# A change to a kernel

A Trainium2 kernel in raw Bass. Each change is traced through the code before it is run; then its result is given, and at the end why.

## The inputs

From the reference program:

~~~python
kernel_name = 'mk_flamingo_gated_d4_seqx_r8_0c566b'
~~~

The reference program's inputs, by name, type and shape:

~~~text
x: float32 [4, 512, 128]
ctx_1024: float32 [4, 32, 128]
mask_1x1xSxS2_ik0: int32 [1, 1, 512, 32]
g_xattn: float32 [4]
g_ffn: float32 [4]
L0_xattn_Wq: float32 [128, 128]
L0_xattn_bq: float32 [128]
L0_xattn_Aq: float32 [8, 128]
L0_xattn_Bq: float32 [128, 8]
L0_xattn_Wk: float32 [128, 128]
L0_xattn_bk: float32 [128]
L0_xattn_Ak: float32 [8, 128]
L0_xattn_Bk: float32 [128, 8]
L0_xattn_Wv: float32 [128, 128]
L0_xattn_bv: float32 [128]
L0_xattn_Av: float32 [8, 128]
L0_xattn_Bv: float32 [128, 8]
L0_xattn_Wo: float32 [128, 128]
L0_xattn_bo: float32 [128]
L0_xattn_Ao: float32 [8, 128]
L0_xattn_Bo: float32 [128, 8]
L0_ffn_gate_w: float32 [32, 128]
L0_ffn_gate_bias: float32 [32]
L0_ffn_expert_gate: float32 [32, 64, 128]
L0_ffn_expert_up: float32 [32, 64, 128]
L0_ffn_expert_down: float32 [32, 128, 64]
L0_ffn_shared_gate: float32 [128, 128]
L0_ffn_shared_up: float32 [128, 128]
L0_ffn_shared_down: float32 [128, 128]
L1_xattn_Wq: float32 [128, 128]
L1_xattn_bq: float32 [128]
L1_xattn_Wk: float32 [128, 128]
L1_xattn_bk: float32 [128]
L1_xattn_Wv: float32 [128, 128]
L1_xattn_bv: float32 [128]
L1_xattn_Wo: float32 [128, 128]
L1_xattn_bo: float32 [128]
L1_ffn_router_w: float32 [8, 128]
L1_ffn_w_fc: float32 [8, 128, 512]
L1_ffn_b_fc: float32 [8, 512]
L1_ffn_w_proj: float32 [8, 512, 128]
L1_ffn_b_proj: float32 [8, 128]
L2_xattn_weight: float32 [128, 128]
L2_xattn_kp_w: float32 [128, 128]
L2_xattn_kp_b: float32 [128]
L2_ffn_gate_w: bfloat16 [32, 128]
L2_ffn_bias: float32 [32]
L2_ffn_W1: bfloat16 [32, 128, 64]
L2_ffn_W3: bfloat16 [32, 128, 64]
L2_ffn_W2: bfloat16 [32, 64, 128]
L2_ffn_sw1: bfloat16 [64, 128]
L2_ffn_sw3: bfloat16 [64, 128]
L2_ffn_sw2: bfloat16 [128, 64]
L3_xattn_Wk: float32 [128, 128]
L3_xattn_Wv: float32 [128, 128]
L3_xattn_bv: float32 [128]
L3_xattn_Wq: float32 [128, 128]
L3_xattn_bq: float32 [128]
L3_xattn_Wo: float32 [128, 128]
L3_xattn_bo: float32 [128]
L3_ffn_router_w: float32 [128, 16]
L3_ffn_expert_bias: float32 [16]
L3_ffn_shared_w1: float32 [1, 128, 512]
L3_ffn_shared_w2: float32 [1, 128, 512]
L3_ffn_shared_w3: float32 [1, 512, 128]
L3_ffn_routed_w1: float32 [16, 128, 128]
L3_ffn_routed_w2: float32 [16, 128, 128]
L3_ffn_routed_w3: float32 [16, 128, 128]
~~~

## The kernel

This version passes the check below. Parts that the changes do not touch are left out, as marked.

~~~python
from contextlib import ExitStack
import concourse.bass as bass
import numpy as np
from concourse import mybir
F32 = mybir.dt.float32
F32R = mybir.dt.float32r
BF16 = mybir.dt.bfloat16
I32 = mybir.dt.int32
ALU = mybir.AluOpType
ACT = mybir.ActivationFunctionType
AX = mybir.AxisListType.X
B, S, D = 4, 512, 128
TB = S // 128
# ... lines 14 to 23 left out
NC = [r + s for r, s in zip(ROUTED, SHARED)]
CB = [B * sum(NC[:l]) for l in range(5)]
# ... lines 26 to 28 left out
FWD_RE_E, FWD_IM_E, FWD_RE_O, FWD_IM_O, W_IM_E, W_RE_E2, INV_RE_E, INV_IM_E, INV_RE_O, INV_IM_O = 0, 2, 4, 6, 8, 9, 10, 12, 14, 16
N_DFT = 18
C_ALL = C_DFT + N_DFT * 128
def constants():
# ... lines 33 to 42 left out
    for blk in range(2):
        n = (i + 128 * blk)[:, None]
        even, odd = 2 * np.pi * n * (2 * h) / 512, 2 * np.pi * n * (2 * h + 1) / 512
# ... lines 46 to 60 left out
    def link(self, ins):
        self.n += 1
        ins.then_inc(self.sem, 1)
        self.eng.wait_ge(self.sem, self.n)
def build(nc, a, out, stages=8):
    with ExitStack() as ctx:
        def sb(name, shape, dt=F32):
            return ctx.enter_context(nc.sbuf_tensor(name, shape, dt))
        def sem(name):
            return ctx.enter_context(nc.semaphore(name))
        psum = ctx.enter_context(nc.psum_tensor("psum", [128, 8, 512], F32))
        bank = [psum[:, i, :] for i in range(8)]
        G, U, W, ACC, T = bank[0:2], bank[2:4], bank[4:6], bank[6], bank[7]
# ... lines 74 to 76 left out
        dft = const[:, C_DFT:].rearrange("p (m h) -> p m h", m=N_DFT)
# ... lines 78 to 87 left out
        xn = sb("xn", [128, B * TB, D])
        xt = sb("xt", [128, 2, S])
# ... lines 90 to 96 left out
        hb = sb("hb", [128, 4, 512])
# ... lines 98 to 100 left out
        wk = sb("wk", [128, 6, 512])
        g_all = sb("g_all", [128, 8])
        tg = sb("tg", [128, 8])
# ... lines 104 to 114 left out
        kmod = sb("kmod", [128, B])
        ctx_mean = sb("ctx_mean", [128, B])
        w2conv = sb("w2conv", [128, 128])
# ... lines 118 to 127 left out
        tgn = sb("tgn", [128, 1])
# ... lines 129 to 166 left out
        v1 = xn[:, 2 * TB:, :].rearrange("p (a k) d -> p a (k d)", a=2)
        w3t = wk[:, 5, 0:384].rearrange("p (m d) -> p m d", m=3)
        ctxt = hb[:, 0, 0:128]
        kv3 = hb[:, 1, 0:256].rearrange("p (m c) -> p m c", m=2)
        ctx_nat = hb[:, 2, 0:128]
# ... lines 172 to 178 stand in the diff
        brow = xn[0:9, 13, :]
        small_bf = xn[:, 14:16, :].rearrange("p a b -> p (a b)").bitcast(BF16)
        sw_bf = small_bf[:, 0:384].rearrange("p (m d) -> p m d", m=3)
        gw2_bf = small_bf[0:32, 384:512]
        bproj = wk[0:24, 5, 384:512]
# ... lines 184 to 190 left out
        def cols4(t):
            return t[:, :].rearrange("p (k c) -> p k c", k=4)
# ... lines 193 to 236 left out
        def quad(r):
            if r < NQ0 - 1:
                return QL0[r][1], QL0[r][2], 0
            if r == NQ0 - 1:
# ... lines 241 to 249 stand in the diff
        def x_num(s, b):
            return UPDATES.index((s, b)) + 1
# ... lines 252 to 258 stand in the diff
            l = max(n for n in range(4) if CB[n] <= k)
            on_dve = min(max(k + 1 - CB[1], 0), B * NC[1]) // 4
            if low_on(l, (k - CB[l]) % NC[l]) == "dve":
# ... lines 262 to 270 left out
        NORM_AT, OUT_AT, XN_AT, ADD_AT, XHI_AT, XLO_AT, SCORE_AT = 0, 2, 3, 3, 5, 6, 8
        ROUTE_AT = [(8, 9, 10, 11, 12, 13, 13), (16, 16, 16, 17, 18, 19, 20), (8, 8, 8, 9, 10, 11, 12), (8, 8, 8, 9, 10, 11, 12)]
        COUNT_AT = 10
        WEIGH_AT = [14, 21, 14, 13]
# ... lines 275 to 286 stand in the diff
        def split_round(l, b, c):
            if l == 3 or c % 4 != 1 or c > 14:
# ... lines 289 to 293 left out
        def _(sp):
# ... lines 295 to 305 left out
            for r in range(NQ):
                if r == QBASE[2]:
                    sp.wait_ge(q["x_done"], x_num(2, 3))
                    sp.dma_start(dft, a["consts"][:, C_DFT:].rearrange("p (m h) -> p m h", m=N_DFT)).then_inc(d_dft, 16)
# ... lines 310 to 358 left out
        def _(pool):
# ... lines 360 to 372 left out
            def rsqrt(s, b):
                pool.wait_ge(q["veps_set"], norm_num(s, b))
                pool.tensor_tensor(rstd[:, :], veps[:, :], neghalf[:, :], ALU.pow).then_inc(q["rstd_set"], 1)
# ... lines 376 to 409 left out
            def router_exp(b, k):
                pool.wait_ge(q["rsm_sub"], b + 1)
# ... lines 412 to 414 left out
            def count2(b):
                pool.wait_ge(q["m_done"], b + 1)
                m_ = selm[:, :, 0:32]
                if b >= 1:
                    pool.tensor_copy(run[:, 0, :], run[:, TB, :]).then_inc(q["pool"], 1)
                for t in range(TB):
                    if b or t:
                        pool.wait_ge(q["pool"], 5 * b + t)
                    pool.tensor_tensor(run[:, t + 1, :], run[:, t, :], m_[:, t, :], ALU.add).then_inc(q["pool"], 1)
                pool.wait_ge(q["pool"], 5 * b + TB)
                pool.tensor_copy(run_bf[:, :, :], run[:, 0:TB, :]).then_inc(q["cum_need"], 1)
            def prob1(i):
                pool.wait_ge(q["s_rec"], i + 1)
                p = wk[:, i % 4, :].rearrange("p (h t) -> p h t", h=HEADS)
                pool.tensor_tensor(p, p, sm1[:, i % 2, :].unsqueeze(2).broadcast_to([128, HEADS, KEYS]),
                                   ALU.mult).then_inc(q["s_prob"], 1)
            for s in range(stages):
                l = s // 2
                if s == 2:
                    pool.wait_ge(q["x_done"], 8)
                    kbd(0)
                    vbd(0)
                    for i in range(16):
# ... lines 438 to 443 left out
                        if k == 2 and b + 1 < B:
                            vbd(b + 1)
# ... lines 446 to 463 stand in the diff
                    pool.tensor_copy(wa_hi[:, 48:51, :], sw_t[:, :, :]).then_inc(q["shared2"], 1)
                for b in range(B):
                    for c in range(NC[l]):
# ... lines 467 to 469 left out
                        if n is not None:
                            if c == NORM_AT:
                                rsqrt(6, n)
                            if c == ADD3_AT:
# ... lines 474 to 487 stand in the diff
        @block.scalar
        def _(act):
# ... lines 490 to 494 left out
            act.activation(tg[:, :], g_all[:, :], ACT.Tanh).then_inc(q["act"], 1)
            act.wait_ge(q["prep_sb"], 9)
            act.activation(rw_hi[:, :], rw[:, :], ACT.Copy).then_inc(q["prep_act"], 1)
            def weights0(r):
                act.wait_ge(q["l0w_ps"], r + 1)
                slot, n, _ = quad(r)
                act.activation(wa_hi[:, slot:slot + n, :], cols4(T)[:, 0:n, :], ACT.Copy).then_inc(q["l0w_hi"], 1)
            def xf(s, b):
                act.wait_ge(q["xt_ps"], tnum(s, b))
                act.activation(xt[:, 0 if s == 2 else b % 2, :], T[:, :], ACT.Copy).then_inc(q["T_free"], 1)
            def softmax_exp(l, b):
# ... lines 506 to 508 left out
                act.activation(wk[:, 2 + b % 2, 0:n], wk[:, b % 2, 0:n], ACT.Exp).then_inc(q["s_exp"], 1)
            def prob_t(l, b):
# ... lines 511 to 513 left out
                act.activation(wk[0:KEYS, 4 + b % 2, :], T[0:KEYS, :], ACT.Copy).then_inc(q["T_free"], 1)
            def exp1(i):
                act.wait_ge(q["s_sub"], i + 1)
                act.activation(wk[:, i % 4, :], wk[:, i % 4, :], ACT.Exp).then_inc(q["s_exp"], 1)
            def prob_t1(i):
# ... lines 519 to 521 left out
                act.activation(wk[:, 4 + i % 2, :], W[i % 2][:, :], ACT.Copy).then_inc(q["p_sb"], 1)
# ... lines 523 to 532 left out
            def pre_x(l, b):
                s = 2 * l + 1
                act.wait_ge(q["xt_ps"], tnum(s, b))
                act.activation(xt_hi[:, b % 2, :], T[:, :], ACT.Copy).then_inc(q["xhi_done"], 1)
            def pre_score(l, b):
                act.wait_ge(q["logits_ps"], fnum(l, b))
                E = N_EXP[l]
                src = T[:, 0:TB * E].rearrange("p (k e) -> p k e", k=TB)
                if l == 1:
                    act.wait_ge(q["rsm_sub"], b + 1)
                    act.activation(rt[:, :, 0:E], rt[:, :, 0:E], ACT.Exp).then_inc(q["score_done"], 1)
                    return
                act.activation(rt[:, :, 0:E], src, ACT.Tanh, scale=0.5).then_inc(q["score_done"], 1)
            def pre_comb(l, b):
                rows = 3 * N_EXP[l]
                act.wait_ge(q["combt_ps"], fnum(l, b))
                act.activation(comb_t[0:rows, b % 2, :], T[:, :].bitcast(BF16)[0:rows, 0:S], ACT.Copy).then_inc(q["combt_done"], 1)
# ... lines 550 to 577 left out
            def project_out(b, j):
# ... lines 579 to 585 left out
                ins.then_inc(q["T_free"], 1)
# ... lines 587 to 597 left out
            for s in range(stages):
                l = s // 2
                if s == 0:
# ... lines 601 to 604 left out
                    for i in range(16):
# ... lines 606 to 614 left out
                                project_out(i // 4 + 1, i % 4 - 1)
                        if stages > 1:
                            if i == 13:
# ... lines 618 to 624 stand in the diff
                    value1(0)
                    exp1(0)
                    for i in range(16):
# ... lines 628 to 637 left out
                                value1(b + 1)
                        if stages > 3:
                            if i == 12:
# ... lines 641 to 653 stand in the diff
                            if c == OUT_AT and b >= 1:
                                out_t(l, b - 1)
                            k = b * NC[l] + c
# ... lines 657 to 673 left out
                            elif b + 1 < B:
                                if c == XHI_AT:
                                    pre_x(l, b + 1)
                                if c == SCORE_AT and l != 1:
                                    pre_score(l, b + 1)
                                if c == COMBT_AT[l]:
# ... lines 680 to 686 stand in the diff
                                i = spectrum_at(c, 4)
                                if i is not None:
                                    act.wait_ge(q["w_ps"], i + 1)
                                    act.activation(wk[:, i, :], T[:, :], ACT.Copy).then_inc(q["w_sb"], 1)
                                    act.wait_ge(q["w_sb"], i + 1)
                                    act.sem_inc(q["T_free"], 1)
# ... lines 693 to 698 left out
        def _(pe):
            t_uses = [0]
            def use_t():
                if t_uses[0]:
                    pe.wait_ge(q["T_free"], t_uses[0])
                t_uses[0] += 1
            def mm(o, l, r, start, stop):
                return pe.matmul(o, l, r, start=start, stop=stop, skip_group_check=True)
# ... lines 707 to 764 left out
            def xt_in(s, b):
                pe.wait_ge(q["ln_done"], norm_num(s, b))
                use_t()
                for k in range(TB):
                    last = pe.transpose(T[:, 128 * k:128 * k + 128], xn[:, xn_rows(s, b) + k, :], ident)
                last.then_inc(q["xt_ps"], 1)
# ... lines 771 to 778 left out
            def probs_t(b):
                pe.wait_ge(q["s_prob"], softmax_num(3, b) + 1)
                use_t()
                for k in range(TB):
                    last = pe.transpose(T[0:KEYS, 128 * k:128 * k + 128], wk[:, 2 + b % 2, KEYS * k:KEYS * k + KEYS], ident)
                last.then_inc(q["p_ps"], 1)
            def values(b):
                use_t()
# ... lines 787 to 792 stand in the diff
                q1_base[b] = t_uses[0]
            def value1(b):
                pe.wait_ge(q["vbd_done"], b + 1)
                use_t()
# ... lines 797 to 801 left out
            def scores1(i):
                b, k = divmod(i, TB)
                if k == 0:
                    pe.wait_ge(q["T_free"], q1_base[b])
# ... lines 806 to 819 left out
            def values1(i):
                b, k = divmod(i, TB)
                pe.wait_ge(q["p_sb"], i + 1)
                if k == 0:
                    pe.wait_ge(q["T_free"], v1_base[b])
                if k == 0 and b >= 1:
                    pe.wait_ge(q["x_done"], x_num(2, b - 1))
# ... lines 827 to 831 left out
            def logits(l, b):
                pe.wait_ge(q["xlo_done"], fnum(l, b))
                use_t()
                E, off = N_EXP[l], (0, 32, 40, 72)[l]
                for k in range(TB):
                    o = T[:, E * k:E * k + E]
                    hi, lo = (t[:, b % 2, 128 * k:128 * k + 128] for t in (xt_hi, xt_lo))
                    rh, rl = rw_hi[:, off:off + E], rw_lo[:, off:off + E]
                    mm(o, lo, rl, True, False)
                    mm(o, lo, rh, False, False)
                    mm(o, hi, rl, False, False)
                    last = mm(o, hi, rh, False, True)
                last.then_inc(q["logits_ps"], 1)
            def running(b):
                pe.wait_ge(q["cum_need"], b + 1)
                use_t()
                o = T[:, 0:128].rearrange("p (k e) -> p k e", k=TB)
                mm(o, tri_bf[:, :], sel_bf[:, :, :], True, False)
                mm(o, ones_bf[:, :], run_bf[:, :, :], False, True).then_inc(q["cum_ps"], 1)
            def comb_in(l, b):
                rows = 3 * N_EXP[l]
                pe.wait_ge(q["comb_done"], fnum(l, b))
                use_t()
                for k in range(TB):
                    last = pe.transpose(T[:, :].bitcast(BF16)[0:rows, 128 * k:128 * k + 128], chl[:, k, 0:rows], ident_bf[:, :])
                last.then_inc(q["combt_ps"], 1)
            def gu(l, b, c):
# ... lines 859 to 861 left out
                hi, lo = xt_hi[:, b % 2, :], xt_lo[:, b % 2, :]
# ... lines 863 to 867 left out
                if l == 1:
                    if k - CB[1] >= 4:
                        pe.wait_ge(q["sg_done"], k - 3)
                    product(bank[k % 4][:, :], gs).then_inc(q["g_done"], 1)
                    if c % 4 == 0:
                        e = k // 4
                        if k - CB[1] >= 8:
                            pe.wait_ge(q["h_done"], k - 4)
                        if c == 0:
                            pe.wait_ge(q["combt_done"], fnum(l, b))
# ... lines 878 to 888 stand in the diff
                if c < ROUTED[l]:
                    if N_EXP[l] == 32:
                        pick = pair_sel[:, 2 * c:2 * c + 2, :].rearrange("p e i -> p (e i)")
                    else:
                        pick = sel16[:, c:c + 1].broadcast_to([48, 128])
                    last = mm(W[k % 2][:, :], pick, comb_t[0:3 * N_EXP[l], b % 2, :], True, True)
                last.then_inc(q["u_done"], 1)
            def down(l, b, c):
                k = knum(l, b, c)
# ... lines 898 to 904 stand in the diff
                    if l == 1:
                        for j in range(3):
# ... lines 907 to 931 left out
            def scores0(i):
                b, k = divmod(i, TB)
                pe.wait_ge(q["T_free"], ready0[(b, 1)])
# ... lines 935 to 948 left out
            def values0(i):
# ... lines 950 to 952 left out
                pe.wait_ge(q["T_free"], ready0[(b, 2)])
# ... lines 954 to 959 left out
            for s in range(stages):
                l = s // 2
                if s == 0:
# ... lines 963 to 966 left out
                    for i in range(16):
# ... lines 968 to 979 left out
                        if stages > 1:
                            if i == 13:
                                xt_in(1, 0)
# ... lines 983 to 989 stand in the diff
                    value1(0)
                    scores1(0)
                    scores1(1)
                    for i in range(16):
# ... lines 994 to 1006 left out
                        if stages > 3:
                            if i == 12:
                                xt_in(3, 0)
# ... lines 1010 to 1026 stand in the diff
                            xt_in(s, b)
                        elif part == 1:
                            logits(l, b)
                        elif part == 2 and l == 2:
# ... lines 1031 to 1038 stand in the diff
                    for c in range(AHEAD):
                        gu(l, 0, c)
                    for b in range(B):
                        for c in range(NC[l]):
# ... lines 1043 to 1049 left out
                            if n is not None:
# ... lines 1051 to 1062 left out
                                if c == 15 and l == 3:
                                    comb_in(3, n)
                            elif b + 1 < B:
                                for at, p in ((PE_XN, 0), (PE_LOGITS, 1), (PE_RUN, 2), (PE_COMB[l], 3)):
                                    if c == at:
# ... lines 1068 to 1074 stand in the diff
                                    for j in range(B):
                                        last = pe.transpose(T[:, 128 * j:128 * j + 128], xt[:, 0, 128 * j:128 * j + 128], ident)
                                    last.then_inc(q["dwt_ps"], 1)
                                i = spectrum_at(c, 0)
                                if i is not None:
# ... lines 1080 to 1082 left out
                                    mm(T[:, :], dft[:, m, :], wk[:, 5, :], True, True).then_inc(q["w_ps"], 1)
                    out_back(l, B - 1)
        @block.vector
        def _(dve):
# ... lines 1087 to 1089 left out
            def norm(s, b):
                moments(s, b)
                scale_rows(s, b)
            def moments(s, b):
                if norm_num(s, b) > 1:
                    dve.wait_ge(q["ln_done"], norm_num(s, b) - 1)
                if s == 0:
                    dve.wait_ge(d_x[b], 16)
                else:
                    dve.wait_ge(q["x_done"], x_num(s - 1, b))
                for k in range(TB):
                    last = dve.bn_stats(stats[:, k, :], x[:, TB * b + k, :])
                link(last)
                for k in range(TB):
                    last = dve.bn_aggr(mv[:, k, :], stats[:, k, :])
                link(last)
                dve.tensor_scalar(veps[:, :], mv[:, :, 1], EPS, None, ALU.add).then_inc(q["veps_set"], 1)
            def scale_rows(s, b):
                dve.wait_ge(q["rstd_set"], norm_num(s, b))
                before = [n for n in NORMS[:NORMS.index((s, b))] if xn_rows(*n) == xn_rows(s, b)][-1:]
                if before and before[0][0] != 4:
                    dve.wait_ge(q["xt_ps"], tnum(*before[0]))
                for k in range(TB):
                    last = dve.tensor_scalar(xn[:, xn_rows(s, b) + k, :], x[:, TB * b + k, :], mv[:, k, 0:1], rstd[:, k:k + 1],
                                             ALU.subtract, ALU.mult)
                last.then_inc(q["ln_done"], 1)
# ... lines 1116 to 1126 left out
                dve.sem_inc(q["T_free"], 1)
# ... lines 1128 to 1145 left out
            def sums1(i):
# ... lines 1147 to 1151 left out
                dve.tensor_scalar(sm1[:, i % 2, :], sm[:, :], anykeep[:, i % TB:i % TB + 1], None, ALU.mult).then_inc(q["s_rec"], 1)
                dve.wait_ge(q["s_rec"], i + 1)
            def update(s, b, src, scale):
                dve.scalar_tensor_tensor(x[:, TB * b:TB * b + TB, :], cols4(src), scale, x[:, TB * b:TB * b + TB, :],
                                         ALU.mult, ALU.add).then_inc(q["x_done"], 1)
            def lo_x(l, b):
                dve.wait_ge(q["xhi_done"], fnum(l, b))
                dve.tensor_tensor(xt_lo[:, b % 2, :], T[:, :], xt_hi[:, b % 2, :].bitcast(F32), ALU.subtract).then_inc(q["xlo_done"], 1)
                dve.wait_ge(q["xlo_done"], fnum(l, b))
                dve.sem_inc(q["T_free"], 1)
# ... lines 1162 to 1178 left out
            def route_shift(l, b):
                if l == 1:
                    E = N_EXP[l]
                    s_ = rt[:, :, 0:E]
                    dve.wait_ge(q["logits_ps"], fnum(l, b))
# ... lines 1184 to 1189 stand in the diff
            def route_scores(l, b):
                E = N_EXP[l]
                s_ = rt[:, :, 0:E]
                c_ = ch[:, :, 0:E]
                if fnum(l, b) > 1:
# ... lines 1195 to 1201 stand in the diff
                    s_ = c_
                else:
                    dve.wait_ge(q["score_done"], fnum(l, b))
                    dve.sem_inc(q["T_free"], 1)
                    off = {0: 0, 2: 32, 3: 64}[l]
                    link(dve.tensor_scalar(s_, s_, 0.5, 0.5, ALU.mult, ALU.add))
                    link(dve.tensor_tensor(c_, s_, rb[:, off:off + E].unsqueeze(1).broadcast_to([128, TB, E]), ALU.add))
# ... lines 1209 to 1237 left out
            def route_top(l, b):
                top_values(ch, N_EXP[l], TOP_K[l])
            def route_mark(l, b):
                top_mark(ch, N_EXP[l], TOP_K[l], mr)
            def route_chosen(l, b):
                E = N_EXP[l]
                s_ = (ch if l == 1 else rt)[:, :, 0:E]
                m_ = selm[:, :, 0:E]
                last = dve.tensor_scalar(m_, mr[:, :, 0:E], TAKEN / 2, None, ALU.is_gt)
                link(last)
                if l == 2:
                    dve.tensor_copy(sel_bf[:, :, :], m_).then_inc(q["m_done"], 1)
                w_ = wsel[:, :, 0:E]
                link(dve.tensor_tensor(w_, m_, s_, ALU.mult))
            def route_weigh(l, b):
                E = N_EXP[l]
                w_ = wsel[:, :, 0:E]
                if l != 3:
                    link(dve.tensor_reduce(wsum[:, :], w_, AX, ALU.add))
                    if l == 0:
                        link(dve.tensor_scalar(wsum[:, :], wsum[:, :], 1e-20, None, ALU.add))
                    if l == 2:
                        link(dve.tensor_scalar(wsum[:, :], wsum[:, :], 1e-12, None, ALU.max))
                    link(dve.reciprocal(wrec[:, :], wsum[:, :]))
                    if l == 0:
                        link(dve.tensor_scalar(wrec[:, :], wrec[:, :], 2.5, None, ALU.mult))
                    link(dve.tensor_tensor(w_, w_, wrec[:, :].unsqueeze(2).broadcast_to([128, TB, E]), ALU.mult))
            def route_end(l, b):
                E = N_EXP[l]
                m_, w_ = selm[:, :, 0:E], wsel[:, :, 0:E]
                if l == 2:
# ... lines 1269 to 1271 left out
                    dve.sem_inc(q["T_free"], 1)
# ... lines 1273 to 1280 left out
            def combt_free(l, b):
                dve.wait_ge(q["combt_done"], fnum(l, b))
                dve.sem_inc(q["T_free"], 1)
            def mult(l, b, c):
                k = knum(l, b, c)
                h = hb[:, k % 4, :]
                dve.wait_ge(q["sg_done"], k + 1)
                if l == 1:
                    dve.wait_ge(q["u_done"], UB[1] + (k - CB[1]) // 4 + 1)
                    dve.tensor_tensor(h, h, W[(k // 4) % 2][:, :], ALU.mult).then_inc(q["h_done"], 1)
                    return
                dve.wait_ge(q["u_done"], UB[l] + k - CB[l] + 1)
                if c < ROUTED[l]:
                    link(dve.tensor_tensor(h, h, U[k % 2][:, :], ALU.mult))
                    dve.tensor_tensor(h, h, W[k % 2][:, :], ALU.mult).then_inc(q["h_done"], 1)
                else:
                    dve.tensor_tensor(h, h, U[k % 2][:, :], ALU.mult).then_inc(q["h_done"], 1)
            def low(l, b, c):
                k = knum(l, b, c)
# ... lines 1300 to 1305 stand in the diff
                dve.tensor_tensor(wa_lo[:, slot:slot + n, :], cols4(T)[:, 0:n, :], wa_hi[:, slot:slot + n, :].bitcast(F32),
                                  ALU.subtract).then_inc(q["l0w_lo"], 1)
                dve.wait_ge(q["l0w_lo"], r + 1)
                dve.sem_inc(q["T_free"], 1)
                dve.sem_inc(q["stage_used"], 1)
# ... lines 1311 to 1319 left out
            def update0(i):
# ... lines 1321 to 1325 left out
                dve.scalar_tensor_tensor(x[:, i, :], ACC[:, 0:128], sm[:, 0:1], x[:, i, :],
                                         ALU.mult, ALU.add).then_inc(q["z_up"], 1)
                if i % TB == TB - 1:
                    dve.wait_ge(q["z_up"], i + 1)
                    dve.sem_inc(q["x_done"], 1)
# ... lines 1331 to 1335 left out
            dve.tensor_copy(lora_bt[:, :, :], cols4(bank[3])[0:R]).then_inc(ps, 1)
            norm(0, 0)
            dve.wait_ge(q["prep_ps"], 3)
            dve.scalar_tensor_tensor(w0, cols4(bank[6]), 2.0, w0t, ALU.mult, ALU.add).then_inc(ps, 1)
            norm(0, 1)
            dve.wait_ge(q["prep_ps"], 5)
            dve.tensor_copy(w1t, cols4(bank[1])).then_inc(ps, 1)
# ... lines 1343 to 1387 left out
            for s in range(stages):
                l = s // 2
                if s == 0:
# ... lines 1391 to 1411 left out
                    if stages > 1:
                        route_pairs(0, 0)
                        route_groups(0, 0)
                        route_top(0, 0)
                        route_mark(0, 0)
# ... lines 1417 to 1423 stand in the diff
                    for i in range(16):
                        b, k = divmod(i, TB)
# ... lines 1426 to 1437 left out
                        if stages > 3:
# ... lines 1439 to 1444 left out
                            if i == 15:
                                route_scores(1, 0)
                                route_top(1, 0)
                                route_mark(1, 0)
                                route_chosen(1, 0)
                                route_weigh(1, 0)
# ... lines 1451 to 1497 stand in the diff
                            if (b or c) and low_on(l, (c - 1) % NC[l]) == "dve":
                                low(l, *divmod(b * NC[l] + c - 1, NC[l]))
                            if c == ADD_AT and b >= 1:
                                dve.wait_ge(q["outt_ps"], fnum(l, b - 1))
                                update(s, b - 1, T, tg[:, 4 + l:5 + l])
                                dve.wait_ge(q["x_done"], x_num(s, b - 1))
                                dve.sem_inc(q["T_free"], 1)
                            n = next3(l, b)
                            if n is not None:
# ... lines 1507 to 1514 left out
                                if c == ADD3_AT:
                                    dve.wait_ge(q["pv_ps"], softmax_num(3, n) + 1)
                                    update(6, n, T, tg[:, 3:4])
                                    dve.wait_ge(q["x_done"], x_num(6, n))
                                    dve.sem_inc(q["T_free"], 1)
# ... lines 1520 to 1536 left out
                            elif b + 1 < B:
# ... lines 1538 to 1545 left out
                                for part, at in zip((route_scores, route_pairs, route_groups, route_top, route_mark, route_chosen, route_weigh), ROUTE_AT[l]):
                                    if c == at:
                                        part(l, b + 1)
                                if c == WEIGH_AT[l]:
# ... lines 1550 to 1566 stand in the diff
                    update(s, B - 1, T, tg[:, 4 + l:5 + l])
                    dve.wait_ge(q["x_done"], x_num(s, B - 1))
                    dve.sem_inc(q["T_free"], 1)
# ... lines 1570 to 1595 left out
~~~

## The check

Each version is built for the chip and then run in the instruction-level simulator with its race detector on. The run must end, and the outputs must be finite and agree with the reference within bounds. A version can fail by a data race, a semaphore race, a deadlock, NaN or inf, wrong values, a read of memory that it has not written, or a refusal by the build. The simulator fills memory that was never written with NaN and refuses most reads of bytes that still belong to an earlier tile.

## Change 1, to the kernel above

~~~diff
--- before.py
+++ after.py
@@ -172,7 +172,8 @@
         kpw_nat = hb[:, 3, 0:128]
         sw_nat = hb[:, 2, 128:512].rearrange("p (m d) -> p m d", m=3)
         rw = hb[:, 3, 128:216]
-        xn4 = xn[:, :, :].rearrange("p (m k) d -> p m (k d)", m=4)
+        freq, halves = xn[:, 2 * TB:3 * TB, :], xn[:, 3 * TB:4 * TB, :]
+        prod2 = wk[:, 5, :].rearrange("p (m d) -> p m d", m=4)
         lora_a, lora_bt = [wk[0:R, i, :].rearrange("p (m d) -> p m d", m=4) for i in (3, 4)]
         lora_b = xn[:, 8, 0:4 * R].rearrange("p (m r) -> p m r", m=4)
         rw_nat, bfc_nat = xn[0:32, 9:12, :], xn[0:32, 12, :]
@@ -241,9 +242,10 @@
                 return 48, 3, 0
             layer = 1 if r < QBASE[2] else 2 if r < QBASE[3] else 3
             return QN[layer][r - QBASE[layer]][1:] + (layer,)
-        NORMS = [(s, b) for s in range(6) for b in range(B)] + [(s, b) for b in range(B) for s in (6, 7)]
-        UPDATES = [(s, b) for s in range(5) for b in range(B)] + [(5, 0), (5, 1), (5, 2), (6, 0), (5, 3),
-                   (6, 1), (7, 0), (6, 2), (7, 1), (6, 3), (7, 2), (7, 3)]
+        NORMS = [(s, b) for s in range(3) for b in range(B)] + [(3, 0), (3, 1), (3, 2), (4, 0), (3, 3), (4, 1), (4, 2),
+                 (5, 0), (5, 1), (4, 3), (5, 2), (5, 3)] + [(s, b) for b in range(B) for s in (6, 7)]
+        UPDATES = [(s, b) for s in range(3) for b in range(B)] + [(3, 0), (4, 0), (3, 1), (4, 1), (3, 2), (4, 2), (3, 3),
+                   (4, 3), (5, 0), (5, 1), (5, 2), (6, 0), (5, 3), (6, 1), (7, 0), (6, 2), (7, 1), (6, 3), (7, 2), (7, 3)]
         X_ORDER = [n for n in NORMS if n[0] != 4]
         def norm_num(s, b):
             return NORMS.index((s, b)) + 1
@@ -252,7 +254,7 @@
         def tnum(s, b):
             return X_ORDER.index((s, b)) + 1
         def xn_rows(s, b):
-            return TB * (b if s == 4 else b % 2)
+            return TB * (2 if s == 4 else b % 2)
         def low_on(l, c):
             return "dve" if l == 1 and c % 4 == 3 else "pool"
         def wait_low(eng, k):
@@ -275,12 +277,19 @@
         COMBT_AT = [16, 23, 16, 15]
         PE_BACK, PE_XN, PE_LOGITS, PE_RUN = 0, 2, 5, 11
         PE_COMB = [13, 19, 13, 12]
-        NORM2_AT, XN2_AT, NORM3_AT, XN3_AT = 4, 7, 9, 12
+        NORM2_AT, XN2_AT = 4, 7
         AHEAD = 3
-        TAP_AT, PE_TAP, TAPW_AT, PE_SPEC = 6, 5, 9, 8
+        TAP_AT, PE_TAP, TAPW_AT, PE_SPEC = 7, 7, 11, 8
         ADD3_AT = 9
         def next3(l, b):
             return b + 1 if l == 3 and b + 1 < B else 0 if l == 2 and b + 1 == B else None
+        def fft_steps(l, b):
+            if l == 1 and b >= 1:
+                return b - 1, (9, 11, 9, 13, 12, 16)
+            if l == 2 and b == 0:
+                return 3, (6, 8, 7, 11, 9, 13)
+            return None, (None,) * 6
+        PRE5 = (17, 19, 17, 20, 21, 19, 22, 23, 24, 25, 28, 27, 30)
         def spectrum_at(c, lag):
             i, odd = divmod(c - lag - PE_SPEC, 2)
             return i if 0 <= i < 5 and not odd else None
@@ -446,18 +455,14 @@
                         if i == 11:
                             rsqrt(s + 1, 0)
                     continue
-                if s == 6:
+                if s in (4, 6):
                     continue
                 if s % 2 == 0:
-                    for b in range(3 if s == 4 else 2, B):
+                    for b in range(2, B):
                         rsqrt(s, b)
                     if s == 0:
                         rsqrt(1, 0)
                     continue
-                if l == 2:
-                    rsqrt(s, 0)
-                if l == 2:
-                    count2(0)
                 if s == 3:
                     pool.wait_ge(q["x_done"], 8)
                     pool.wait_ge(q["prep_sb"], 10)
@@ -474,14 +479,23 @@
                                 rsqrt(7, n)
                         elif b + 1 < B and c == NORM_AT:
                             rsqrt(s, b + 1)
+                        n, at = fft_steps(l, b)
+                        if n is not None and c == at[0]:
+                            rsqrt(4, n)
+                        if l == 1 and b + 1 == B:
+                            if c == PRE5[0]:
+                                rsqrt(5, 0)
+                            if c == PRE5[8]:
+                                count2(0)
                         if l == 1 and b + 1 < B and c in range(SCORE_AT, SCORE_AT + 8, 2):
                             router_exp(b + 1, (c - SCORE_AT) // 2)
                         if l == 2 and b + 1 < B and c == COUNT_AT:
                             count2(b + 1)
-                        if b + 1 == B and l < 2:
-                            for j, at in enumerate((NORM_AT, NORM2_AT, NORM3_AT)):
-                                if c == at and (j < 2 or s == 3):
-                                    rsqrt(s + 1, j)
+                        if l == 0 and b + 1 == B:
+                            if c == NORM_AT:
+                                rsqrt(2, 0)
+                            if c == NORM2_AT:
+                                rsqrt(2, 1)
                         r = split_round(l, b, c)
                         if r is not None:
                             split_low(r)
@@ -618,7 +632,7 @@
                                 pre_x(0, 0)
                             if i == 15:
                                 pre_score(0, 0)
-                elif s == 6:
+                elif s in (4, 6):
                     continue
                 elif s == 2:
                     query1(0)
@@ -641,13 +655,9 @@
                                 pre_x(1, 0)
                             if i == 15:
                                 pre_score(1, 0)
-                elif s == 4:
-                    pass
                 else:
-                    if l == 2:
-                        pre_x(l, 0)
-                        pre_score(l, 0)
-                    pre_comb(l, 0)
+                    if l != 2:
+                        pre_comb(l, 0)
                     for b in range(B):
                         for c in range(NC[l]):
                             unit(l, b, c)
@@ -680,7 +690,14 @@
                                     pre_comb(l, b + 1)
                             elif s == 1 and c == XHI_AT:
                                 xf(s + 1, 0)
-                            elif s == 3:
+                            if l == 1 and b + 1 == B:
+                                if c == PRE5[3]:
+                                    pre_x(2, 0)
+                                if c == PRE5[6]:
+                                    pre_score(2, 0)
+                                if c == PRE5[12]:
+                                    pre_comb(2, 0)
+                            if l == 1 and b == 0:
                                 if c == TAPW_AT:
                                     act.wait_ge(q["dwt_ps"], 1)
                                     act.activation(wk[:, 5, :], T[:, :], ACT.Copy).then_inc(q["T_free"], 1)
@@ -787,6 +804,23 @@
                 for k in range(TB):
                     last = mm(T[:, 128 * k:128 * k + 128], wk[0:KEYS, 4 + b % 2, 128 * k:128 * k + 128], v3[:, b, :], True, True)
                 last.then_inc(q["pv_ps"], 1)
+            def transform(n):
+                pe.wait_ge(q["fft_in"], n + 1)
+                use_t()
+                for i, (m, j) in enumerate(((FWD_RE_E, 0), (FWD_IM_E, 0), (FWD_RE_O, 2), (FWD_IM_O, 2))):
+                    o = T[:, 128 * i:128 * i + 128]
+                    mm(o, dft[:, m, :], halves[:, j, :], True, False)
+                    last = mm(o, dft[:, m + 1, :], halves[:, j + 1, :], False, True)
+                last.then_inc(q["fft_ps"], 1)
+            def inverse(n):
+                pe.wait_ge(q["prod_done"], n + 1)
+                use_t()
+                for i, (re, im, j) in enumerate(((INV_RE_E, INV_IM_E, 0), (INV_RE_E + 1, INV_IM_E + 1, 0),
+                                                 (INV_RE_O, INV_IM_O, 2), (INV_RE_O + 1, INV_IM_O + 1, 2))):
+                    o = T[:, 128 * i:128 * i + 128]
+                    mm(o, dft[:, re, :], freq[:, j, :], True, False)
+                    last = mm(o, dft[:, im, :], freq[:, j + 1, :], False, True)
+                last.then_inc(q["inv_ps"], 1)
             def query1(b):
                 use_t()
                 mm(T[:, :], wq1[:, :], xt[:, 0, :], True, True).then_inc(q["q1_ps"], 1)
@@ -878,11 +912,11 @@
                         mm(W[e % 2][:, :], sel8[:, c // 4:c // 4 + 1].broadcast_to([24, 128]),
                            comb_t[0:24, b % 2, :], True, True).then_inc(q["u_done"], 1)
                     return
-                if k - CB[l] >= 2 or l == 3:
-                    pe.wait_ge(q["sg_done"], k - 1)
+                if k - CB[l] >= 2 or l >= 2:
+                    pe.wait_ge(q["sg_done"], max(k - 1, CB[2]) if l == 2 else k - 1)
                 product(G[k % 2][:, :], gs).then_inc(q["g_done"], 1)
-                if k - CB[l] >= 2 or l == 3:
-                    pe.wait_ge(q["h_done"], k - 1)
+                if k - CB[l] >= 2 or l >= 2:
+                    pe.wait_ge(q["h_done"], max(k - 1, CB[2]) if l == 2 else k - 1)
                 last = product(U[k % 2][:, :], us)
                 if c == 0:
                     pe.wait_ge(q["combt_done"], fnum(l, b))
@@ -898,7 +932,7 @@
                 s = slots(l, c)[2]
                 wh, wl = (wa_hi, wa_lo) if l in (0, 2) else (wb_hi, wb_lo)
                 if c == 0:
-                    if b or l == 3:
+                    if b or l >= 2:
                         pe.wait_ge(q["outt_done"], fnum(l, b) - 1)
                     else:
                         pe.wait_ge(q["x_done"], x_num(2 * l, B - 1))
@@ -983,7 +1017,7 @@
                             if i == 14:
                                 logits(0, 0)
                     values0(15)
-                elif s == 6:
+                elif s in (4, 6):
                     continue
                 elif s == 2:
                     query1(0)
@@ -1010,17 +1044,6 @@
                             if i == 13:
                                 logits(1, 0)
                     values1(15)
-                elif s == 4:
-                    pe.wait_ge(q["fft_in"], 1)
-                    for i, (m, lo) in enumerate(((FWD_RE_E, 0), (FWD_IM_E, 0), (FWD_RE_O, 2), (FWD_IM_O, 2))):
-                        mm(bank[i][:, :], dft[:, m, :], hb[:, lo, :], True, False)
-                        mm(bank[i][:, :], dft[:, m + 1, :], hb[:, lo + 1, :], False, True).then_inc(q["fft_ps"], 1)
-                    yo = [xn4[:, 0, :], xn4[:, 2, :], hb[:, 0, :], hb[:, 2, :]]
-                    for i, (bk, mr_, mi_, re, im) in enumerate(((4, INV_RE_E, INV_IM_E, yo[0], yo[1]), (5, INV_RE_E + 1, INV_IM_E + 1, yo[0], yo[1]),
-                                                               (6, INV_RE_O, INV_IM_O, yo[2], yo[3]), (7, INV_RE_O + 1, INV_IM_O + 1, yo[2], yo[3]))):
-                        pe.wait_ge(q["prod_done"], 1 + i // 2)
-                        mm(bank[bk][:, :], dft[:, mr_, :], re, True, False)
-                        mm(bank[bk][:, :], dft[:, mi_, :], im, False, True).then_inc(q["inv_ps"], 1)
                 else:
                     def pre(b, part):
                         if part == 0:
@@ -1031,8 +1054,8 @@
                             running(b)
                         elif part == 3:
                             comb_in(l, b)
-                    for p in range(0 if l == 2 else 3, 4):
-                        pre(0, p)
+                    if l != 2:
+                        pre(0, 3)
                     pe.wait_ge(q["stage_used"], NQ if l == 3 else QBASE[l + 1])
                     if l == 2:
                         pe.wait_ge(q["shared2"], 1)
@@ -1068,7 +1091,21 @@
                                         pre(b + 1, p)
                             elif s == 1 and c == PE_XN:
                                 xt_in(s + 1, 0)
-                            elif s == 3:
+                            n, at = fft_steps(l, b)
+                            if c == at[2]:
+                                transform(n)
+                            if c == at[4]:
+                                inverse(n)
+                            if l == 1 and b + 1 == B:
+                                if c == PRE5[2]:
+                                    xt_in(5, 0)
+                                if c == PRE5[5]:
+                                    logits(2, 0)
+                                if c == PRE5[9]:
+                                    running(0)
+                                if c == PRE5[11]:
+                                    comb_in(2, 0)
+                            if l == 1 and b == 0:
                                 if c == PE_TAP:
                                     pe.wait_ge(q["dw_done"], 1)
                                     use_t()
@@ -1184,6 +1221,8 @@
                     src = T[:, 0:TB * E].rearrange("p (k e) -> p k e", k=TB)
                     link(dve.tensor_reduce(wsum[:, :], src, AX, ALU.max))
                     dve.tensor_tensor(s_, src, wsum[:, :].unsqueeze(2).broadcast_to([128, TB, E]), ALU.subtract).then_inc(q["rsm_sub"], 1)
+                    dve.wait_ge(q["rsm_sub"], b + 1)
+                    dve.sem_inc(q["T_free"], 1)
             def route(l, b):
                 for part in (route_scores, route_pairs, route_groups, route_top, route_mark, route_chosen, route_weigh):
                     part(l, b)
@@ -1195,7 +1234,6 @@
                     dve.wait_ge(q["comb_done"], fnum(l, b) - 1)
                 if l == 1:
                     dve.wait_ge(q["score_done"], fnum(l, b))
-                    dve.sem_inc(q["T_free"], 1)
                     link(dve.tensor_reduce(wsum[:, :], s_, AX, ALU.add))
                     link(dve.reciprocal(wrec[:, :], wsum[:, :]))
                     link(dve.tensor_tensor(c_, s_, wrec[:, :].unsqueeze(2).broadcast_to([128, TB, E]), ALU.mult))
@@ -1300,6 +1338,37 @@
                 dve.wait_ge(q["hhi_done"], k + 1)
                 dve.tensor_tensor(h_lo[:, k % 3, :], hb[:, k % 4, :], h_hi[:, k % 3, :].bitcast(F32),
                                   ALU.subtract).then_inc(q["hlo_dve"], 1)
+            def split_halves(n):
+                dve.wait_ge(q["ln_done"], norm_num(4, n))
+                dve.tensor_tensor(halves[:, 0:2, :], freq[:, 0:2, :], freq[:, 2:4, :], ALU.add)
+                dve.tensor_tensor(halves[:, 2:4, :], freq[:, 0:2, :], freq[:, 2:4, :], ALU.subtract).then_inc(q["fft_in"], 1)
+            def filter_products(n):
+                dve.wait_ge(q["w_sb"], 5)
+                dve.wait_ge(q["fft_ps"], n + 1)
+                dve.wait_ge(q["fft_in"], n + 1)
+                w = wk[:, 0:5, 128 * n:128 * n + 128]
+                xr_e, xi_e, xr_o, xi_o = [T[:, 128 * i:128 * i + 128].unsqueeze(1).broadcast_to([128, 2, 128]) for i in range(4)]
+                dve.tensor_tensor(freq[:, 0:2, :], w[:, 0:2, :], xr_e, ALU.mult)
+                dve.tensor_tensor(prod2[:, 0:2, :], w[:, 1:3, :], xi_e, ALU.mult)
+                dve.tensor_tensor(freq[:, 2:4, :], w[:, 3:5, :], xr_o, ALU.mult)
+                dve.tensor_tensor(prod2[:, 2, :], w[:, 4, :], T[:, 384:512], ALU.mult)
+                link(dve.tensor_tensor(prod2[:, 3, :], w[:, 3, :], T[:, 384:512], ALU.mult))
+                dve.sem_inc(q["T_free"], 1)
+                dve.tensor_tensor(freq[:, 0:4:2, :], freq[:, 0:4:2, :], prod2[:, 0:4:2, :], ALU.subtract)
+                dve.tensor_tensor(freq[:, 1:4:2, :], freq[:, 1:4:2, :], prod2[:, 1:4:2, :], ALU.add).then_inc(q["prod_done"], 1)
+            def fft_update(n):
+                if n == 0:
+                    link(dve.tensor_scalar(tgn[:, :], tg[:, 2:3], -1.0, None, ALU.mult))
+                xv = x[:, TB * n:TB * n + TB, :].rearrange("p (h k) d -> p h k d", h=2)
+                even, odd = cols4(T)[:, 0:2, :], cols4(T)[:, 2:4, :]
+                dve.wait_ge(q["inv_ps"], n + 1)
+                for h in range(2):
+                    last = dve.scalar_tensor_tensor(xv[:, h], even, tg[:, 2:3], xv[:, h], ALU.mult, ALU.add)
+                link(last)
+                dve.scalar_tensor_tensor(xv[:, 0], odd, tg[:, 2:3], xv[:, 0], ALU.mult, ALU.add)
+                dve.scalar_tensor_tensor(xv[:, 1], odd, tgn[:, 0:1], xv[:, 1], ALU.mult, ALU.add).then_inc(q["x_done"], 1)
+                dve.wait_ge(q["x_done"], x_num(4, n))
+                dve.sem_inc(q["T_free"], 1)
             def weights0(r):
                 slot, n, _ = quad(r)
                 dve.wait_ge(q["l0w_hi"], r + 1)
@@ -1417,7 +1486,7 @@
                         route_chosen(0, 0)
                         route_weigh(0, 0)
                         route_end(0, 0)
-                elif s == 6:
+                elif s in (4, 6):
                     continue
                 elif s == 2:
                     shift1(0)
@@ -1451,47 +1520,9 @@
                                 route_end(1, 0)
                     dve.wait_ge(q["pv_ps"], 16)
                     update(s, 3, ACC, tg[:, 1:2])
-                elif s == 4:
-                    norm(s, 3)
-                    dve.wait_ge(q["ln_done"], norm_num(s, B - 1))
-                    blk = xn[:, :, :].rearrange("p (b k) d -> p b k d", b=B)
-                    hv = hb[:, :, :].rearrange("p m (b d) -> p m b d", b=B)
-                    dve.tensor_tensor(hv[:, 0], blk[:, :, 0, :], blk[:, :, 2, :], ALU.add)
-                    dve.tensor_tensor(hv[:, 1], blk[:, :, 1, :], blk[:, :, 3, :], ALU.add)
-                    dve.tensor_tensor(hv[:, 2], blk[:, :, 0, :], blk[:, :, 2, :], ALU.subtract)
-                    dve.tensor_tensor(hv[:, 3], blk[:, :, 1, :], blk[:, :, 3, :], ALU.subtract).then_inc(q["fft_in"], 1)
-                    dve.wait_ge(q["w_sb"], 5)
-                    dve.wait_ge(q["fft_in"], 1)
-                    for par in range(2):
-                        y = xn4 if par == 0 else hb
-                        xr, xi = bank[2 * par], bank[2 * par + 1]
-                        wr, wi, wr2 = (wk[:, 0, :], wk[:, 1, :], wk[:, 2, :]) if par == 0 else (wk[:, 3, :], wk[:, 4, :], wk[:, 3, :])
-                        dve.wait_ge(q["fft_ps"], 4 if par == 1 else 2)
-                        dve.tensor_tensor(y[:, 0, :], wr, xr[:, :], ALU.mult)
-                        dve.tensor_tensor(y[:, 1, :], wi, xi[:, :], ALU.mult)
-                        dve.tensor_tensor(y[:, 2, :], wi, xr[:, :], ALU.mult)
-                        link(dve.tensor_tensor(y[:, 3, :], wr2, xi[:, :], ALU.mult))
-                        dve.tensor_tensor(y[:, 0, :], y[:, 0, :], y[:, 1, :], ALU.subtract)
-                        dve.tensor_tensor(y[:, 2, :], y[:, 2, :], y[:, 3, :], ALU.add).then_inc(q["prod_done"], 1)
-                    link(dve.tensor_scalar(tgn[:, :], tg[:, 2:3], -1.0, None, ALU.mult))
-                    xv = x[:, :, :].rearrange("p (b h k) d -> p b h k d", b=B, h=2)
-                    even, odd = [psum[:, m:m + 2, :].rearrange("p k (b d) -> p b k d", b=B) for m in (4, 6)]
-                    dve.wait_ge(q["inv_ps"], 2)
-                    for b in range(B):
-                        for h in range(2):
-                            last = dve.scalar_tensor_tensor(xv[:, b, h], even[:, b], tg[:, 2:3], xv[:, b, h], ALU.mult, ALU.add)
-                    link(last)
-                    dve.wait_ge(q["inv_ps"], 4)
-                    for b in range(B):
-                        dve.scalar_tensor_tensor(xv[:, b, 0], odd[:, b], tg[:, 2:3], xv[:, b, 0], ALU.mult, ALU.add)
-                        dve.scalar_tensor_tensor(xv[:, b, 1], odd[:, b], tgn[:, 0:1], xv[:, b, 1], ALU.mult, ALU.add).then_inc(q["x_done"], 1)
                 else:
-                    if l == 2:
-                        norm(s, 0)
-                        lo_x(l, 0)
-                        route(l, 0)
-                        route_end(l, 0)
-                    combt_free(l, 0)
+                    if l != 2:
+                        combt_free(l, 0)
                     for b in range(B):
                         for c in range(NC[l]):
                             mult(l, b, c)
@@ -1550,17 +1581,48 @@
                                     route_end(l, b + 1)
                                 if c == COMBT_AT[l]:
                                     combt_free(l, b + 1)
-                            elif l < 2:
-                                if s == 3 and c == TAP_AT:
-                                    for j in range(B):
-                                        last = dve.tensor_scalar(xt[:, 0, 128 * j:128 * j + 128], w2conv[:, :], kmod[:, j:j + 1], None, ALU.mult)
-                                    last.then_inc(q["dw_done"], 1)
-                                for j, (at, xn_at) in enumerate(((NORM_AT, XN_AT), (NORM2_AT, XN2_AT), (NORM3_AT, XN3_AT))):
-                                    if j < 2 or s == 3:
-                                        if c == at:
-                                            moments(s + 1, j)
-                                        if c == xn_at:
-                                            scale_rows(s + 1, j)
+                            n, at = fft_steps(l, b)
+                            if c == at[0]:
+                                moments(4, n)
+                            if c == at[1]:
+                                scale_rows(4, n)
+                                split_halves(n)
+                            if c == at[3]:
+                                filter_products(n)
+                            if c == at[5]:
+                                fft_update(n)
+                            if l == 0 and b + 1 == B:
+                                if c == NORM_AT:
+                                    moments(2, 0)
+                                if c == XN_AT:
+                                    scale_rows(2, 0)
+                                if c == NORM2_AT:
+                                    moments(2, 1)
+                                if c == XN2_AT:
+                                    scale_rows(2, 1)
+                            if l == 1 and b == 0 and c == TAP_AT:
+                                for j in range(B):
+                                    last = dve.tensor_scalar(xt[:, 0, 128 * j:128 * j + 128], w2conv[:, :], kmod[:, j:j + 1], None, ALU.mult)
+                                last.then_inc(q["dw_done"], 1)
+                            if l == 1 and b + 1 == B:
+                                if c == PRE5[0]:
+                                    moments(5, 0)
+                                if c == PRE5[1]:
+                                    scale_rows(5, 0)
+                                if c == PRE5[4]:
+                                    lo_x(2, 0)
+                                if c == PRE5[6]:
+                                    route_scores(2, 0)
+                                if c == PRE5[7]:
+                                    route_top(2, 0)
+                                    route_mark(2, 0)
+                                if c == PRE5[8]:
+                                    route_chosen(2, 0)
+                                    route_weigh(2, 0)
+                                if c == PRE5[10]:
+                                    route_end(2, 0)
+                                if c == PRE5[12]:
+                                    combt_free(2, 0)
                     if low_on(l, NC[l] - 1) == "dve":
                         low(l, B - 1, NC[l] - 1)
                     dve.wait_ge(q["outt_ps"], fnum(l, B - 1))
~~~

### Trace

1. Hunks in order.
- Views: `xn4` goes; `freq` = xn rows 8..11, `halves` = rows 12..15, `prod2` = `wk[:, 5]`.
- `NORMS`, `UPDATES`: stage 4 interleaved with stages 3 and 5. `xn_rows(4, b)` = 8.
- `TAP_AT` 7, `PE_TAP` 7, `TAPW_AT` 11; `fft_steps` and `PRE5` added.
- Pool: rsqrt(4,n) goes by `fft_steps`; rsqrt(5,0), count2(0) move into layer 1.
- Act: pre_x, pre_score, pre_comb of (2,0) move to l=1, b=3; spectrum copies move to b=0.
- PE: `transform` and `inverse` through T; `gu` and `down` waits for l=2; old stage 4 removed.
- DVE: `T_free` moves into `route_shift`; per-batch FFT functions; old stage 4 removed.

2. Do the norm counts match execution? Numbers: (3,0) 13, (3,1) 14, (3,2) 15, (4,0) 16, (3,3) 17, (4,1) 18, (4,2) 19, (5,0) 20, (5,1) 21, (4,3) 22, (5,2) 23. DVE at l=1, b=1 runs (3,2) at c=0/3, then (4,0) at 9/11. b=2 runs (3,3), (4,1). b=3 runs (4,2) at 9/11, then (5,0) at 17/19. l=2, b=0 runs (5,1) at 0/3 and (4,3) at 6/8; b=1 runs (5,2). Pool calls rsqrt in the same order. The shared mv and rstd are never refilled between a moments and its scale_rows.

3. Update counts: (3,0) 13, (4,0) 14, (3,1) 15, (4,1) 16, (3,2) 17, (4,2) 18, (3,3) 19, (4,3) 20, (5,0) 21. Execution: (3,0) at b=1, c=3; (4,0) at b=1, c=16; and so on; (3,3) after the loop; (4,3) at l=2, c=13; (5,0) at l=2, b=1, c=3. `fft_update` increments once, on its last write. The counts agree.

4. xn rows 8..15: who used them? v1 covers them in stage 2; its last PE read precedes `dve.wait_ge(q["pv_ps"], 16)`. The small prep views lie under v1 as well; their users are partly left out. For n>=1, scale_rows skips the xt_ps wait because `before[0][0]` is 4. PE's inverse(n-1) read freq, and fft_update(n-1) waited `inv_ps` n. Halves were read by transform(n-1), and filter_products waited `fft_ps` n. Rows 0..3 for (5,0): before is (3,2), and its xt_ps is waited. All of these are ordered.

5. Arithmetic. halves 0,1 = blk0+blk2, blk1+blk3; 2,3 the differences. transform fills T columns with re_e, im_e, re_o, im_o. Each pair starts and stops before the next start, so the bank-wide bit clear of `first_mm` that the Trainium skill's PSUM page describes hurts no open sum. Products: freq0 = w0·re_e, freq1 = w1·re_e, prod0 = w1·im_e, prod1 = w2·im_e, freq2 = w3·re_o, freq3 = w4·re_o, prod2 = w4·im_o, prod3 = w3·im_o. Subtract hits rows 0,2, add rows 1,3. These are the old formulas. inverse gives even k0, k1, odd k0, k1; the update adds even to both halves and odd with signs tg, tgn. The values match the removed code.

6. Same-engine hazards there. The fifth product is linked before the subtract and before `T_free`. The split is followed by a wait on `fft_in` before freq is overwritten. The x even update is linked before the odd one, and x_done is waited before T is freed. tgn is linked once at n=0. No DVE read-after-write is left bare.

7. wk[:, 5]: Act writes it from T at c=11, b=0; spectrum matmuls read it at PE c=8..16. Is prod2's first write, at b=1, c=13, behind them? `dve.wait_ge(q["w_sb"], 5)` needs the fifth copy, which waits `w_ps` 5. Yes. The five slots of wk then stay until n=3 at l=2, c=11; next3 begins attention 3 only at l=2, b=3.

8. Can the tap deadlock? PE order on T at l=1, b=0: 2 xt_in, 5 logits, 7 tap, 8,10,12,14,16 spectrum, 19 comb_in. PE at 7 waits dw_done (DVE 7) and the logits release, now in route_shift. Its call site is left out; router_exp at Pool c=8 needs `rsm_sub`, so about DVE 8. DVE 8 needs gu(8), issued AHEAD=3, at PE 5. PE 8 waits for Act 11, needing gu(11), which belongs to PE iteration 8. The printed lines do not show gu and down ahead of this point (1043 to 1049 are left out), but they stand before the T work. Spectrum 1 at PE 10 waits Act 12 (gu from PE 9); spectrum 4 at PE 16 waits Act 18 (gu from PE 15); comb_in at PE 19 waits Act 20 and DVE 21 (gu from PE 18). No cycle.

9. Does the earlier `T_free` uncover a reader? After the subtract T is not read for l=1: Act's Exp and route_scores read rt. The wait on rsm_sub stands before the increment.

10. FFT for n=0..2: PE 9 waits DVE 11 (gu from PE 8); DVE 13 needs gu from PE 10; PE 12 waits DVE 13; DVE 16 needs gu from PE 13; for n=0 and 1 comb_in at PE 19 then gets T. For n=3: PE 7 waits DVE 8, where route_scores frees T before split_halves; DVE 8 needs gu from PE 5. PE 9 waits DVE 11, gu from PE 8. running at PE 11 waits DVE 13, gu from PE 10. route_end at DVE 14 needs gu(14) from PE 11. It closes at exactly the lookahead, with none to spare for running.

11. PRE5 at b=3: PE 17 waits DVE 19 (gu from 16); PE 19 waits DVE 21 (gu from 18), itself behind Act 20; scores at 22 need gu(22) from PE 19. count2(0) on Pool 24 waits DVE 24. PE 25 waits Pool 24; DVE 28 needs gu(28) from PE 25. low(27) on DVE 28 reuses an h_lo slot last read by down(24), already issued. PE 27 waits DVE 28; Act and DVE 30 need gu(30) from PE 27. No cycle.

12. Are buffers of (2,0) free at b=3? Units there read slot 1 of xt_hi, xt_lo, comb_t; the early work writes slot 0, last read at b=2. chl was read by comb_in(1,3), released through combt_done. rt and ch are past the routing of (1,3).

13. Layer handover without the FFT barrier. gu(2,0,0) waits sg_done and h_done at `max(k - 1, CB[2])` = CB[2]: all four layer-1 G banks and both W banks are drained. At CB[2]+2 it waits CB[2]+1, which is unit k-2 finished. down at c=0 waits outt_done 8, the copy of ACC for (1,3). Act's writes to hb at l=2 start rest on left-out lines of unit; the 2-to-3 handover already has no such barrier.

14. Spectrum needs dft before PE 8 of b=0. The DMA waits only x_done 12, which layer 1 start already has; the PE-side d_dft wait is in left-out lines. New operands are fp32 SBUF for matmul and at most one PSUM input on DVE, so they are legal, and nothing new is allocated.

15. Weighing: no fault is found on the printed lines. The riskiest new access is scale_rows(4,n) overwriting freq without an xt_ps wait, closed by `dve.wait_ge(q["inv_ps"], n + 1)` in fft_update. The residual risk sits in left-out waits at the 1-to-2 handover and in the tight lookahead. The forecast is a pass.

Verdict before the run: it passes the check (chance of passing: 77 in 100).

### Result

The version passed the check.

## Why change 1 passed

A near version deadlocked:

~~~text
DeadlockException: Deadlock detected!
simulate(): machine quiescent with 37 timeline(s) still parked — deadlock:
  core 0 I-10634: parked on SemWait { wait: SyncWait { sync_type: semaphore, id: 134, ant_name: Some("sg_done"), wait_mode: sem_ge_imm, wait_value: Some(80), wait_reg: None }, receive_overhead_ns: 11 }
  core 0 I-142: parked on SemWait { wait: SyncWait { sync_type: semaphore, id: 157, ant_name: Some("stage_used"), wait_mode: sem_ge_imm, wait_value: Some(33), wait_reg: None }, receive_overhead_ns: 0 }
[cut]
~~~

From that version to this one:

~~~diff
--- before.py
+++ after.py
@@ -1222,4 +1222,6 @@
                     link(dve.tensor_reduce(wsum[:, :], src, AX, ALU.max))
                     dve.tensor_tensor(s_, src, wsum[:, :].unsqueeze(2).broadcast_to([128, TB, E]), ALU.subtract).then_inc(q["rsm_sub"], 1)
+                    dve.wait_ge(q["rsm_sub"], b + 1)
+                    dve.sem_inc(q["T_free"], 1)
             def route(l, b):
                 for part in (route_scores, route_pairs, route_groups, route_top, route_mark, route_chosen, route_weigh):
@@ -1233,5 +1235,4 @@
                 if l == 1:
                     dve.wait_ge(q["score_done"], fnum(l, b))
-                    dve.sem_inc(q["T_free"], 1)
                     link(dve.tensor_reduce(wsum[:, :], s_, AX, ALU.add))
                     link(dve.reciprocal(wrec[:, :], wsum[:, :]))
~~~

The change moves the tap transposes and the spectrum to l == 1, b == 0 and puts `transform(n)` and `inverse(n)` into later trips. In the l == 1 batches with `b + 1 < B`, they take T between `logits(1, b + 1)` at trip 5 and `comb_in` at 19. The single T bank is handed on by counting `T_free`, so logits must release it early. The new pair in `route_shift`, `dve.wait_ge(q["rsm_sub"], b + 1)` then `dve.sem_inc(q["T_free"], 1)`, does so after the subtract, T's last l == 1 reader.

The near version released T in `route_scores`, at DVE trip 16 by `ROUTE_AT[1]`. PE stands in `use_t()` at trip 7. With `AHEAD = 3`, gu(16) is issued only at PE trip 13, so the engines wait on each other.

The message parks an instruction at `sg_done` 80, likely `mult` waiting for `k + 1` with k = 79. If NC[0] is 17, which is not printed, that is c = 11, just past gu(10), the last issued when PE stops at trip 7. The `stage_used` 33 wait is likely a consequence. The deciding rule comes from the code, and the message confirms the hang. The old kernel kept the tap and spectrum in the last batch, where no logits held T.

On a chip. No chip run of this version is shown, and a pass in the simulator leaves that open.

The trace in hindsight. The forecast was right. Steps 8 and 9 decided it: T is released in `route_shift`, before the tap at PE 7, and nothing at l == 1 reads T afterwards.

Step 10 is false at "with none to spare for running". By the trace's own order, PE trip 11 has issued gu(14), while running needs T from DVE trip 13, so one trip is spare. `route_end` at 14 gates `comb_in` at PE 13, after gu(16). The exact fit is the tap copy: PE 8 waits Act 11.

Step 8 rested on the left-out call of `route_shift` and on gu standing before the T work. Step 13's `hb` handover and step 14's `dft` wait also rested on left-out lines. The pass settles these doubts for the simulator.

To carry over. When new users of a shared PSUM bank are placed between an existing fill and its release, find the trip of that release and check that the filling engine's lookahead reaches it. Moving the release up to the bank's last reader is sound only if that read is complete before the release and no later step reads the released data from the bank.
